# A change to a kernel

A Trainium2 kernel in Tile. Each change is traced through the code before it is run; then its result is given, and at the end why.

## The inputs

From the reference program:

~~~python
kernel_name = 'mk_flamingo_gated_d2_seqx_r4_61b352'
~~~

The reference program's inputs, by name, type and shape:

~~~text
x: float32 [4, 512, 512]
ctx_1024: float32 [4, 512, 256]
g_xattn: float32 [2]
g_ffn: float32 [2]
L0_xattn_Wq: float32 [128, 256]
L0_xattn_bq: float32 [128]
L0_xattn_Wk: float32 [128, 256]
L0_xattn_bk: float32 [128]
L0_ffn_pweight: float32 [512, 512, 4]
L0_ffn_nweight: float32 [512, 512, 4]
L0_ffn_exps: float32 [4]
L0_ffn_bexps: float32 [4]
L0_ffn_mask_weight: float32 [4]
L0_ffn_scale: float32 [1]
L0_ffn_pbias: float32 [512, 4]
L0_ffn_nbias: float32 [512, 4]
L0_ffn_biasscale: float32 [1]
L1_xattn_Wq: float32 [512, 2048]
L1_xattn_Wk: float32 [256, 2048]
L1_xattn_Wv: float32 [256, 2048]
L1_xattn_Wo: float32 [2048, 512]
L1_xattn_gq: float32 [128]
L1_xattn_gk: float32 [128]
L1_ffn_topk_idx: int32 [2, 256, 4]
L1_ffn_topk_weight: float32 [2, 256, 4]
L1_ffn_gate_weight: float32 [16, 352, 512]
L1_ffn_up_weight: float32 [16, 352, 512]
L1_ffn_down_weight: float32 [16, 512, 352]
~~~

## The kernel

This version passes the check below. Parts that the changes do not touch are left out, as marked.

~~~python
import heapq
from contextlib import ExitStack
import concourse.bass as bass
import concourse.tile as tile
from concourse import mybir
from concourse.masks import make_identity
from concourse._compat import with_exitstack
F32 = mybir.dt.float32
I32 = mybir.dt.int32
AF = mybir.ActivationFunctionType
ALU = mybir.AluOpType
AX = mybir.AxisListType
P = 128
NB = 4
S = 512
DM = 512
CD = 256
D = 128
H = 16
G = 2
NG = H // G
NE = 16
FF = 352
TOPK = 4
NBITS = 4
NC = S // P
KC = DM // P
CC = CD // P
FCH = [(0, 128), (128, 128), (256, 96)]
NSLOT = 2 * NE - 1
SPILL = 1
TB = 32
NT = P // TB
EPS = 1e-5
STEP = float(2**NBITS - 1)
MAGIC = 12582912.0
SMALL = {}
_at = 0
for _name, _n in (
    ("g_xattn", 2), ("g_ffn", 2), ("exps", NBITS), ("bexps", NBITS), ("mask", NBITS),
    ("scale", 1), ("biasscale", 1), ("bq", 1), ("bk", 1), ("gq", 1), ("gk", 1),
    ("pbias", KC * NBITS), ("nbias", KC * NBITS), ("topw", NC * TOPK),
):
    SMALL[_name] = (_at, _at + _n)
    _at += _n
NSMALL = _at
@with_exitstack
def tile_gated_decoder(
    ctx: ExitStack,
    tc: tile.TileContext,
    x_d: bass.AP,
    ctxT_d: bass.AP,
    small_d: bass.AP,
    topi_d: bass.AP,
    wq0_d: bass.AP,
    wk0_d: bass.AP,
    pw_d: bass.AP,
    nw_d: bass.AP,
    wq1_d: bass.AP,
    wk1_d: bass.AP,
    wv1_d: bass.AP,
    wo1_d: bass.AP,
    gate_d: bass.AP,
    up_d: bass.AP,
    down_d: bass.AP,
    out_d: bass.AP,
):
    nc = tc.nc
    const = ctx.enter_context(tc.tile_pool(name="const", bufs=1))
    work = ctx.enter_context(tc.tile_pool(name="work", bufs=2))
    tiny = ctx.enter_context(tc.tile_pool(name="tiny", bufs=8))
    psum = ctx.enter_context(tc.tile_pool(name="psum", bufs=2, space=bass.MemoryType.PSUM))
    dram = ctx.enter_context(tc.tile_pool(name="dram", bufs=1, space=bass.MemoryType.DRAM))
    layer0 = ExitStack()
    pool0 = layer0.enter_context(tc.tile_pool(name="layer0", bufs=2))
    def ps(tag, bufs):
        return psum.tile([P, 512], F32, tag=tag, bufs=bufs, name=tag)
    def ps_a():
        return ps("psA", 3)
    def ps_s():
        return ps("psS", 2)
    def ps_t():
        return ps("psT", 2)
    def ps_o():
        return ps("psO", 1)
    def big():
        return work.tile([P, 4, 512], F32, tag="big", bufs=2, name="big")
    def lnt():
        return work.tile([P, KC, S], F32, tag="lnT", bufs=2, name="lnT")
    def row(tag, bufs):
        return work.tile([P, 512], F32, tag=tag, bufs=bufs, name=tag)
    def col(n, tag):
        return tiny.tile([P, n], F32, tag=tag, name=tag)
    x_sb = const.tile([P, NB * NC, DM], F32, name="x_sb")
    ctxT_v = ctxT_d.rearrange("(c p) t -> p c t", p=P)
    x_v = x_d.rearrange("(t p) d -> p t d", p=P)
    out_v = out_d.rearrange("(t p) d -> p t d", p=P)
    ctxs = {}
    def load_ctx(b):
        t = work.tile([P, CC, S], F32, tag="ctx", name="ctx")
        for c in range(CC):
            nc.sync.dma_start(t[:, c, :], ctxT_v[:, c, b * S : (b + 1) * S])
        ctxs[b] = t
    def load_x(b):
        nc.sync.dma_start(x_sb[:, b * NC : (b + 1) * NC, :], x_v[:, b * NC : (b + 1) * NC, :])
    wq0 = const.tile([P, CC, D], F32, name="wq0")
    nc.sync.dma_start(wq0, wq0_d.rearrange("(c p) d -> p c d", p=P))
    load_ctx(0)
    wk0 = const.tile([P, CC, D], F32, name="wk0")
    nc.sync.dma_start(wk0, wk0_d.rearrange("(c p) d -> p c d", p=P))
    small = const.tile([P, NSMALL], F32, name="small")
    nc.sync.dma_start(small, small_d)
    load_x(0)
    load_ctx(1)
    topi = const.tile([P, NC * TOPK], I32, name="topi")
    ident = const.tile([P, P], F32, name="ident")
    make_identity(nc, ident)
    ones = const.tile([P, P], F32, name="ones")
    nc.gpsimd.memset(ones, 1.0)
    mhalf = const.tile([P, 16], F32, name="mhalf")
    nc.gpsimd.memset(mhalf, -0.5)
    same = const.tile([P, P], F32, name="same")
    nc.vector.tensor_reduce(
        same.rearrange("p (a r) -> p r a", r=TB)[:, :, 0],
        ident.rearrange("p (a r) -> p r a", r=TB), AX.X, ALU.add,
    )
    for a in range(1, P // TB):
        nc.vector.tensor_copy(same[:, a * TB : (a + 1) * TB], same[:, 0:TB])
    mine = const.tile([P, G * S // TB], F32, name="mine")
    nc.vector.tensor_reduce(
        mine[:, 0 : P // TB], ident.rearrange("p (a r) -> p a r", r=TB), AX.X, ALU.add
    )
    for c in range(1, G * NC):
        nc.vector.tensor_copy(mine[:, c * (P // TB) : (c + 1) * (P // TB)], mine[:, 0 : P // TB])
    def sm(name):
        lo, hi = SMALL[name]
        return small[:, lo:hi]
    tg = const.tile([P, 4], F32, name="tg")
    nc.scalar.activation(tg, small[:, 0:4], AF.Tanh)
    gqk = const.tile([P, 1], F32, name="gqk")
    nc.vector.tensor_scalar(gqk, sm("gq"), sm("gk"), float(D) ** -0.5, ALU.mult, ALU.mult)
    def rsqrt(out, v, n):
        nc.gpsimd.tensor_tensor(out, v, mhalf[:, :n], ALU.pow)
    def layernorm_rows(b):
        mv = tiny.tile([P, NC, 2], F32, tag="mv", name="mv")
        for c in range(NC):
            st = col(6, "st")
            nc.vector.bn_stats(st, x_sb[:, b * NC + c, :])
            nc.vector.bn_aggr(mv[:, c, :], st)
        ve = col(NC, "ve")
        nc.vector.tensor_scalar(ve, mv[:, :, 1], EPS, None, ALU.add)
        rs = col(NC, "rs")
        rsqrt(rs, ve, NC)
        return mv, rs
    def normalised(b, c, mv, rs):
        xn = row("xn", 2)
        nc.vector.tensor_scalar(
            xn, x_sb[:, b * NC + c, :], mv[:, c, 0:1], rs[:, c : c + 1], ALU.subtract, ALU.mult
        )
        return xn
    def layernorm_T(b):
        t = lnt()
        mv, rs = layernorm_rows(b)
        for c in range(NC):
            xn = normalised(b, c, mv, rs)
            pt = ps_t()
            for k in range(KC):
                nc.tensor.transpose(pt[:, k * P : (k + 1) * P], xn[:, k * P : (k + 1) * P], ident)
            nc.scalar.copy(
                t[:, :, c * P : (c + 1) * P], pt.rearrange("p (k q) -> p k q", k=KC)
            )
        return t
    def softmax(sc, scale=None):
        nmax = col(1, "nmax")
        nc.vector.tensor_reduce(nmax, sc, AX.X, ALU.max, negate=True)
        if scale is not None:
            sb = col(1, "sb")
            nc.vector.tensor_tensor(sb, nmax, scale, ALU.mult)
            nmax = sb
        e = row("prob", 3)
        den = col(1, "den")
        nc.scalar.activation(
            e, sc, AF.Exp, bias=nmax, scale=1.0 if scale is None else scale, accum_out=den
        )
        rden = col(1, "rden")
        nc.vector.reciprocal(rden, den)
        nc.vector.tensor_scalar(e, e, rden, None, ALU.mult)
        return e
    def transpose_probs(e, dst, c):
        pt = ps_t()
        for k in range(4):
            nc.tensor.transpose(pt[:, k * P : (k + 1) * P], e[:, k * P : (k + 1) * P], ident)
        src = pt.rearrange("p (k q) -> p k q", k=4)
        if c % 2:
            nc.scalar.copy(dst[:, :, c * P : (c + 1) * P], src)
        else:
            nc.vector.tensor_copy(dst[:, :, c * P : (c + 1) * P], src)
    def turn_probs(e, tP, c):
        nc.vector.transpose(tP[:, :, c, :], e.rearrange("p (j r) -> p j r", r=TB))
    def move_probs(tP):
        pT = work.tile([P, NT, NC, P], F32, tag="big", bufs=2, name="big")
        for g in range(NT):
            for t in range(NT):
                nc.sync.dma_start(
                    pT[t * TB : (t + 1) * TB, g].rearrange("r j q -> r (j q)"),
                    tP[g * TB : (g + 1) * TB, t * NC : (t + 1) * NC].rearrange("r j c q -> r (j c q)"),
                )
        return pT
    def add_to_x(t, src, gate):
        nc.vector.scalar_tensor_tensor(x_sb[:, t, :], src, gate, x_sb[:, t, :], ALU.mult, ALU.add)
    def l0_scores(b):
        qk = []
        for w, bias in ((wq0, sm("bq")), (wk0, sm("bk"))):
            pp = ps_a()
            for c in range(CC):
                nc.tensor.matmul(
                    pp, w[:, c, :], ctxs[b][:, c, :], start=(c == 0), stop=(c == CC - 1)
                )
            t = row("qT", 3)
            nc.scalar.activation(t, pp, AF.Identity, bias=bias)
            qk.append(t)
        es = []
        for c in range(NC):
            sc = ps_s()
            nc.tensor.matmul(sc, qk[0][:, c * P : (c + 1) * P], qk[1], start=True, stop=True)
            es.append(softmax(sc))
        return es
    def l0_apply(b, es):
        lx = layernorm_T(b)
        at = big()
        for c in range(NC):
            transpose_probs(es[c], at, c)
        for c in range(NC):
            pp = ps_a()
            for k in range(KC):
                nc.tensor.matmul(
                    pp, lx[:, k, c * P : (c + 1) * P], at[:, k, :], start=(k == 0), stop=(k == KC - 1)
                )
            add_to_x(b * NC + c, pp, tg[:, 0:1])
    em = const.tile([P, NBITS], F32, name="em")
    nc.scalar.activation(em, sm("mask"), AF.Tanh, scale=0.5)
    nc.vector.tensor_scalar(em, em, 1.0, 0.25, ALU.add, ALU.mult)
    nc.vector.tensor_tensor(em, em, sm("exps"), ALU.mult)
    nc.vector.tensor_scalar(em, em, sm("scale"), None, ALU.mult)
    w0 = work.tile([P, KC, DM], F32, tag="tP", bufs=2, name="w0")
    pw_v = pw_d.rearrange("(c p) n o -> c p n o", p=P)
    nw_v = nw_d.rearrange("(c p) n o -> c p n o", p=P)
    HB = NBITS // 2
    def load_bits(i):
        c, n = divmod(i, 2)
        pw = pool0.tile([P, HB, DM], F32, tag="pw", name="pw")
        nw = pool0.tile([P, HB, DM], F32, tag="nw", name="nw")
        nc.sync.dma_start(pw, pw_v[c, :, n * HB : (n + 1) * HB, :])
        nc.sync.dma_start(nw, nw_v[c, :, n * HB : (n + 1) * HB, :])
        return pw, nw
    def weigh_bits(i, pw, nw):
        c, n = divmod(i, 2)
        nc.scalar.activation(pw, pw, AF.Tanh, scale=0.5)
        nc.scalar.activation(nw, nw, AF.Tanh, scale=0.5)
        nc.gpsimd.tensor_tensor(pw, pw, nw, ALU.subtract)
        for j in range(HB):
            bit = n * HB + j
            e = em[:, bit : bit + 1]
            if bit == 0:
                nc.vector.tensor_scalar(w0[:, c, :], pw[:, j, :], e, None, ALU.mult)
            else:
                nc.vector.scalar_tensor_tensor(
                    w0[:, c, :], pw[:, j, :], e, w0[:, c, :], ALU.mult, ALU.add
                )
    bits = {0: load_bits(0)}
    load_x(1)
    bits[1] = load_bits(1)
    for b in range(2, NB):
        load_x(b)
    nc.sync.dma_start(topi, topi_d)
    es = l0_scores(0)
    for b in range(NB):
        load_ctx((b + 2) % NB)
        nxt = l0_scores(b + 1) if b + 1 < NB else None
        l0_apply(b, es)
        es = nxt
        for i in (2 * b, 2 * b + 1):
            weigh_bits(i, *bits[i])
            if i + 2 < 2 * KC:
                bits[i + 2] = load_bits(i + 2)
    def bcast(ap, shape):
        return ap.to_broadcast(shape)
    tw = const.tile([P, NC * TOPK], F32, name="tw")
    nc.vector.tensor_scalar(tw, sm("topw"), tg[:, 3:4], 0.5, ALU.mult, ALU.mult)
    posi = const.tile([P, TOPK, NC], I32, name="posi")
    rowi = const.tile([P, NSLOT], I32, name="rowi")
    wrow = const.tile([P, KC + len(FCH), NE], I32, name="wrow")
    over = const.tile([P, 1], I32, name="over")
    list_d = dram.tile([NSLOT * P, 1], I32, name="list_d")
    xn_d = dram.tile([S, DM], F32, name="xn_d")
    y_d = dram.tile([NSLOT * P, DM], F32, name="y_d")
    more_d = dram.tile([NSLOT * P, DM], F32, name="more_d")
    def route():
        def small_tile(shape, tag, dtype=F32):
            return pool0.tile(shape, dtype, tag=tag, bufs=1, name=tag)
        CE = [P, NC, NE]
        lower = small_tile([P, P], "lower")
        nc.gpsimd.affine_select(
            lower, ones, [[1, P]], ALU.is_gt, 0.0, base=0, channel_multiplier=-1
        )
        ei = small_tile([P, NE], "ei", I32)
        nc.gpsimd.iota(ei, [[1, NE]], base=0, channel_multiplier=0)
        ef = small_tile([P, NE], "ef")
        nc.vector.tensor_copy(ef, ei)
        toki = small_tile([P, NC], "toki", I32)
        nc.gpsimd.iota(toki, [[P, NC]], base=0, channel_multiplier=1)
        parti = small_tile([P, 1], "parti", I32)
        nc.gpsimd.iota(parti, [[0, 1]], base=0, channel_multiplier=1)
        partf = small_tile([P, 1], "partf")
        nc.vector.tensor_copy(partf, parti)
        zero = row("xg", 1)
        nc.gpsimd.memset(zero, 0.0)
        blank = y_d[(NE + SPILL) * P :, :].rearrange("(s p) d -> p s d", p=P)
        nc.gpsimd.dma_start(blank, zero.unsqueeze(1).broadcast_to([P, NSLOT - NE - SPILL, DM]))
        none = small_tile([P, NSLOT], "none", I32)
        nc.gpsimd.memset(none, 0)
        nc.gpsimd.dma_start(list_d.rearrange("(p b) o -> p (b o)", p=P), none)
        idx = small_tile([P, NC * TOPK], "idx")
# ... lines 324 to 369 left out
        nc.vector.tensor_tensor(jump, jump, isover, ALU.mult)
        nc.vector.tensor_tensor(jump, jump, blk, ALU.subtract)
        nc.vector.tensor_tensor(jump, jump, ef_b, ALU.add)
        pos = small_tile(CE, "pos")
        nc.vector.scalar_tensor_tensor(
            pos.rearrange("p c e -> p (c e)"), jump.rearrange("p c e -> p (c e)"), float(P),
            rank.rearrange("p c e -> p (c e)"), ALU.mult, ALU.add,
        )
        posf = small_tile([P, TOPK, NC], "posf")
        for k in range(TOPK):
            nc.vector.tensor_tensor(hit[:, k], hit[:, k], pos, ALU.mult)
            nc.vector.tensor_reduce(posf[:, k], hit[:, k], AX.X, ALU.add)
        nc.vector.tensor_copy(posi, posf)
        KE = [P, NE, NE]
        cmp = row("xgT", 1)[:, 0 : NE * NE].rearrange("p (k e) -> p k e", e=NE)
        nc.vector.tensor_tensor(
            cmp, upto.unsqueeze(1).broadcast_to(KE), ef.unsqueeze(2).broadcast_to(KE), ALU.is_le
        )
        oe = small_tile([P, NE], "oe")
        nc.vector.tensor_reduce(oe, cmp, AX.X, ALU.add)
        nc.vector.tensor_scalar(oe, oe, float(NE - 1), None, ALU.min)
        oer = small_tile([P, KC + len(FCH), NE], "oer")
        for k in range(KC + len(FCH)):
            size, at = (DM, k * P) if k < KC else (FF, (k - KC) * P)
            nc.vector.tensor_scalar(oer[:, k], oe, float(size), partf, ALU.mult, ALU.add)
            nc.vector.tensor_scalar(oer[:, k], oer[:, k], float(at), None, ALU.add)
        nc.vector.tensor_copy(wrow, oer)
        for k in range(TOPK):
            for c in range(NC):
                nc.gpsimd.indirect_dma_start(
                    out=list_d[:, :],
                    out_offset=bass.IndirectOffsetOnAxis(ap=posi[:, k, c : c + 1], axis=0),
                    in_=toki[:, c : c + 1],
                    in_offset=None,
                )
        nc.gpsimd.dma_start(rowi, list_d.rearrange("(b p) o -> p (b o)", p=P))
    db = const.tile([P, KC, NBITS], F32, name="db")
    dbf = db.rearrange("p c n -> p (c n)")
    nc.vector.tensor_tensor(dbf, sm("pbias"), sm("nbias"), ALU.subtract)
    bcol = const.tile([P, KC], F32, name="bcol")
    lo = SMALL["bexps"][0]
    nc.vector.tensor_scalar(bcol, db[:, :, 0], small[:, lo : lo + 1], None, ALU.mult)
    for n in range(1, NBITS):
        nc.vector.scalar_tensor_tensor(
            bcol, db[:, :, n], small[:, lo + n : lo + n + 1], bcol, ALU.mult, ALU.add
        )
    nc.vector.tensor_scalar(bcol, bcol, -1.0, 1.0, ALU.max, ALU.min)
    nc.vector.tensor_scalar(bcol, bcol, STEP, None, ALU.mult)
    nc.vector.tensor_scalar(bcol, bcol, MAGIC, None, ALU.add)
    nc.vector.tensor_scalar(bcol, bcol, MAGIC, None, ALU.subtract)
    nc.vector.tensor_scalar(bcol, bcol, 1.0 / STEP, sm("biasscale"), ALU.mult, ALU.mult)
    nc.vector.tensor_scalar(bcol, bcol, tg[:, 2:3], None, ALU.mult)
    pb = ps_o()
    for c in range(KC):
        bb = tiny.tile([P, P], F32, tag="bb", bufs=2, name="bb")
        nc.vector.tensor_scalar(bb, ones, bcol[:, c : c + 1], None, ALU.mult)
        nc.tensor.matmul(pb[:, c * P : (c + 1) * P], bb, ident, start=True, stop=True)
    brow = row("y", 2)
    nc.vector.tensor_copy(brow, pb)
    def linear(b, lx, chunks):
        for c in chunks:
            t = b * NC + c
            nc.gpsimd.tensor_tensor(x_sb[:, t, :], x_sb[:, t, :], brow, ALU.add)
            pp = ps_a()
            for k in range(KC):
                nc.tensor.matmul(
                    pp, lx[:, k, c * P : (c + 1) * P], w0[:, k, :], start=(k == 0), stop=(k == KC - 1)
                )
            add_to_x(t, pp, tg[:, 2:3])
    for b in range(NB - 1):
        if b == 2:
            route()
        if b < NB - 2:
            linear(b, layernorm_T(b), range(NC))
    lx1 = {}
    wq_v = wq1_d.rearrange("(c p) n -> p c n", p=P)
    wk_v = wk1_d.rearrange("(c p) n -> p c n", p=P)
    wv_v = wv1_d.rearrange("(c p) n -> p c n", p=P)
    wo_v = wo1_d.rearrange("(h p) n -> p h n", p=P)
    GD = G * D
    groups = [(b, g) for b in range(NB) for g in range(NG)]
    wq_of, wkv_of, wo_of = {}, {}, {}
    q_of, sq_of, rq_of, kn_of, k_of, v_of, o_of = {}, {}, {}, {}, {}, {}, {}
    turned, moved, ends = {}, {}, {}
    n_heads = G * len(groups)
    def cols(m):
        g = groups[m][1]
        return slice(g * GD, (g + 1) * GD)
    def load_wkv(m):
        t = work.tile([P, CC, 2, GD], F32, tag="wkv", name="wkv")
        nc.sync.dma_start(t[:, :, 0, :], wk_v[:, :, cols(m)])
        nc.sync.dma_start(t[:, :, 1, :], wv_v[:, :, cols(m)])
        wkv_of[m] = t
    def load_wq(m):
        t = work.tile([P, KC, GD], F32, tag="wq", name="wq")
        nc.sync.dma_start(t, wq_v[:, :, cols(m)])
        wq_of[m] = t
    def load_wo(m):
        g = groups[m][1]
        t = work.tile([P, G, DM], F32, tag="wo", name="wo")
        nc.sync.dma_start(t, wo_v[:, g * G : (g + 1) * G, :])
        wo_of[m] = t
    clock, pending, serial = [0], [], iter(range(1 << 30))
    def later(n, f):
        heapq.heappush(pending, (clock[0] + n, next(serial), f))
    def tick(n=1):
        clock[0] += n
        while pending and pending[0][0] <= clock[0]:
            heapq.heappop(pending)[2]()
    def keys_values(m, chunks):
        b, wkv = groups[m][0], wkv_of[m]
        if m not in v_of:
            kn_of[m] = work.tile([P, NC, GD], F32, tag="kn", bufs=1, name="kn")
            v_of[m] = work.tile([P, NC, GD], F32, tag="v", bufs=3, name="v")
        kn, v = kn_of[m], v_of[m]
        def copies(c, pp):
            nc.scalar.copy(kn[:, c, :], pp[:, 0:GD])
            nc.scalar.copy(v[:, c, :], pp[:, GD : 2 * GD])
        for c in chunks:
            pp = ps_a()
            for k in range(CC):
                nc.tensor.matmul(
                    pp,
                    ctxs[b][:, k, c * P : (c + 1) * P],
                    wkv[:, k, :, :].rearrange("p a n -> p (a n)"),
                    start=(k == 0),
                    stop=(k == CC - 1),
                )
                tick()
            later(1, lambda c=c, pp=pp: copies(c, pp))
        if chunks[-1] < NC - 1:
            return
        st = {}
        def squares():
            st["sq"] = work.tile([P, NC, GD], F32, tag="sq", bufs=1, name="ksq")
            nc.scalar.activation(st["sq"], kn, AF.Square)
        def scale():
            kss = col(NC * G, "kss")
            nc.vector.tensor_reduce(
                kss, st["sq"].rearrange("p c (h d) -> p (c h) d", h=G), AX.X, ALU.add
            )
            nc.vector.tensor_scalar(kss, kss, 1.0 / D, EPS, ALU.mult, ALU.add)
            rk = col(NC * G, "rk")
            rsqrt(rk, kss, NC * G)
            kn_v = kn.rearrange("p c (h d) -> p c h d", h=G)
# ... lines 515 to 519 left out
        def turn():
            st["tK"] = work.tile([P, NT, G, NC, TB], F32, tag="tK", bufs=1, name="tK")
            for c in range(NC):
                nc.vector.transpose(
                    st["tK"][:, :, :, c, :].rearrange("p j h q -> p h j q"),
                    kn[:, c, :].rearrange("p (h j r) -> p h j r", h=G, r=TB),
                )
        def put_out():
            st["k_d"] = dram.tile([NT, TB, NT, G * P], F32, tag="k_d", bufs=2, name="k_d")
            nc.scalar.dma_start(
                st["k_d"].rearrange("t r j q -> (t r) (j q)"),
                st["tK"].rearrange("p j h c q -> p (j h c q)"),
            )
        def take_in():
            kT = work.tile([P, NT, G, P], F32, tag="kT", name="kT")
            for j in range(NT):
                nc.scalar.dma_start(
                    kT[j * TB : (j + 1) * TB].rearrange("r t h q -> r t (h q)"),
                    st["k_d"][:, :, j, :].rearrange("t r q -> r t q"),
                )
            k_of[m] = kT
# ... lines 541 to 545 left out
    def queries(m, h):
        b, wq = groups[m][0], wq_of[m]
        if h == 0:
            sq_of[m] = work.tile([P, G, S], F32, tag="sq", bufs=1, name="sq")
            q_of[m] = []
        sq = sq_of[m]
        pp = ps_a()
        for k in range(KC):
            nc.tensor.matmul(
                pp, wq[:, k, h * D : (h + 1) * D], lx1[b][:, k, :], start=(k == 0), stop=(k == KC - 1)
            )
            tick()
        def copies():
            nc.scalar.activation(sq[:, h, :], pp, AF.Square)
            qT = row("qT", 3)
            nc.scalar.activation(qT, pp, AF.Identity, scale=gqk)
            q_of[m].append(qT)
        later(1, copies)
        if h < G - 1:
            return
        n = G * S // TB
        st = {}
        def part():
            st["part"] = col(n, "part")
            nc.vector.tensor_reduce(
                st["part"], sq.rearrange("p h (j r) -> p (h j) r", r=TB), AX.X, ALU.add,
                apply_transpose=True,
            )
        def total():
            st["pq"] = ps_t()
            nc.tensor.matmul(st["pq"][:, 0:n], same, st["part"], start=True, stop=True)
        def scale():
            own = col(n, "own")
            nc.vector.tensor_tensor(own, st["pq"][:, 0:n], mine, ALU.mult)
            v = col(G * NC, "qss")
            nc.vector.tensor_reduce(v, own.rearrange("p (c a) -> p c a", a=NT), AX.X, ALU.add)
            nc.vector.tensor_scalar(v, v, 1.0 / D, EPS, ALU.mult, ALU.add)
            rq_of[m] = col(G * NC, "rq")
            rsqrt(rq_of[m], v, G * NC)
        later(2, part)
        later(8, total)
        later(9, scale)
    def scores(i, c):
        m, h = divmod(i, G)
        sc = ps_s()
# ... lines 591 to 593 left out
        st = {}
        def top():
            scale = rq_of[m][:, h * NC + c : h * NC + c + 1]
            nmax = col(1, "nmax")
            nc.vector.tensor_reduce(nmax, sc, AX.X, ALU.max, negate=True)
            sb = col(1, "sb")
            nc.vector.tensor_tensor(sb, nmax, scale, ALU.mult)
            st["e"] = row("prob", 3)
            st["den"] = col(1, "den")
            e, x = st["e"], sc
            if i == n_heads - 1:
                e = e.rearrange("p (k t r) -> p k t r", k=NC, r=TB)
                x = sc.rearrange("p (t k r) -> p k t r", t=NT, r=TB)
            nc.scalar.activation(e, x, AF.Exp, bias=sb, scale=scale, accum_out=st["den"])
        def share():
            rden = col(1, "rden")
            nc.vector.reciprocal(rden, st["den"])
            nc.vector.tensor_scalar(st["e"], st["e"], rden, None, ALU.mult)
        def turn():
            if i == n_heads - 1:
                ends[c] = st["e"]
                return
            if c == 0:
                turned[i] = work.tile([P, S // TB, NC, TB], F32, tag="tP", bufs=2, name="tP")
            turn_probs(st["e"], turned[i], c)
            if c == NC - 1:
                moved[i] = move_probs(turned.pop(i))
# ... lines 621 to 624 left out
    def values(i):
        m, h = divmod(i, G)
        if h == 0:
            o_of[m] = work.tile([P, G, S], F32, tag="oT", name="oT")
        v, oT, pT = v_of[m], o_of[m], moved.pop(i)
        po = ps_o()
        for k in range(NC):
# ... lines 632 to 634 left out
            tick()
        def copy():
            nc.scalar.copy(
                oT[:, h, :].rearrange("p (c g r) -> p c g r", c=NC, r=TB),
                po.rearrange("p (g c r) -> p c g r", c=NC, r=TB),
            )
        later(0, copy)
    def end_turn(c):
        if c == 0:
            ends["pT"] = big()
        e, pt = ends.pop(c), ps_t()
        for k in range(NC):
            nc.tensor.transpose(pt[:, k * P : (k + 1) * P], e[:, k * P : (k + 1) * P], ident)
        tick(0.5)
        dst = ends["pT"][:, :, c * P : (c + 1) * P]
        copy = nc.scalar.copy if c % 2 else nc.vector.tensor_copy
        later(0, lambda: copy(dst, pt.rearrange("p (k q) -> p k q", k=NC)))
    def end_values(c):
        m, h = divmod(n_heads - 1, G)
        po = ps_a()
        for k in range(NC):
            nc.tensor.matmul(
                po[:, 0:P], v_of[m][:, k, h * D : (h + 1) * D],
                ends["pT"][:, k, c * P : (c + 1) * P], start=(k == 0), stop=(k == NC - 1),
            )
        tick(1)
        later(0, lambda: nc.scalar.copy(o_of[m][:, h, c * P : (c + 1) * P], po[:, 0:P]))
    def project(m, chunks):
        b, g = groups[m]
        oT, wo = o_of[m], wo_of[m]
        def add(t, pp):
            add_to_x(t, pp, tg[:, 1:2])
            if g == NG - 1 and b > 0:
                nc.sync.dma_start(out_v[:, t, :], x_sb[:, t, :])
# ... lines 669 to 679 left out
    def moe_rows():
        stats = {}
        def chunk(c):
            xn = normalised(0, c, *stats[0])
            later(1, lambda: nc.sync.dma_start(xn_d[c * P : (c + 1) * P, :], xn))
        return [lambda: stats.update({0: layernorm_rows(0)})] + [
            lambda c=c: chunk(c) for c in range(NC)
        ]
    def gather(out, table, k, s):
        nc.gpsimd.indirect_dma_start(
            out=out,
            out_offset=None,
            in_=table,
            in_offset=bass.IndirectOffsetOnAxis(
                ap=wrow[: out.shape[0], k, s - NE : s - NE + 1], axis=0
            ),
        )
    def load_hidden(s):
        gu = moe.tile([P, 2, KC, FF], F32, tag="gu", name="gu")
        if s < NE:
            nc.sync.dma_start(gu[:, 0], gate_d[s].rearrange("(c p) n -> p c n", p=P))
            nc.sync.dma_start(gu[:, 1], up_d[s].rearrange("(c p) n -> p c n", p=P))
        else:
            for k in range(KC):
                gather(gu[:, 0, k, :], gate_v, k, s)
                gather(gu[:, 1, k, :], up_v, k, s)
        blocks.setdefault(s, {})["gu"] = gu
    def load_down(s):
        dn = moe.tile([P, len(FCH), DM], F32, tag="dn", name="dn")
        if s < NE:
            nc.sync.dma_start(dn[:, 0:2, :], down_d[s, 0:256, :].rearrange("(c p) n -> p c n", p=P))
            nc.sync.dma_start(dn[:96, 2, :], down_d[s, 256:352, :])
        else:
            for f, (_, n) in enumerate(FCH):
                gather(dn[:n, f, :], down_v, KC + f, s)
        blocks.setdefault(s, {})["dn"] = dn
    def load_rows(s):
        xg = row("xg", 1)
        nc.gpsimd.indirect_dma_start(
            out=xg,
            out_offset=None,
            in_=xn_d[:, :],
            in_offset=bass.IndirectOffsetOnAxis(ap=rowi[:, s : s + 1], axis=0),
        )
        blocks.setdefault(s, {})["xg"] = xg
    def rows_T(st):
        pt = ps_t()
        for k in range(KC):
            nc.tensor.transpose(pt[:, k * P : (k + 1) * P], st["xg"][:, k * P : (k + 1) * P], ident)
        st["xgT"] = row("xgT", 1)
        nc.scalar.copy(st["xgT"], pt)
    def hidden(st, a):
        st[a] = ps_a()
        for k in range(KC):
            nc.tensor.matmul(
                st[a][:, :FF], st["xgT"][:, k * P : (k + 1) * P], st["gu"][:, a, k, :],
                start=(k == 0), stop=(k == KC - 1),
            )
            tick(0.7)
    def gate(st):
        hh = moe.tile([P, FF], F32, tag="hh", name="hh")
        nc.scalar.activation(hh, st[0][:, :FF], AF.Tanh, scale=0.5)
        nc.vector.scalar_tensor_tensor(hh, hh, 1.0, st[0][:, :FF], ALU.add, ALU.mult)
        st["hh"] = hh
    def gated(st):
        nc.vector.tensor_tensor(st["hh"], st["hh"], st[1][:, :FF], ALU.mult)
    def hidden_T(st):
        pt = ps_t()
        for f, (lo, n) in enumerate(FCH):
            nc.tensor.transpose(pt[:n, f * P : (f + 1) * P], st["hh"][:, lo : lo + n], ident)
        hT = moe.tile([P, len(FCH) * P], F32, tag="hT", name="hT")
        nc.scalar.copy(hT[:, 0 : 2 * P], pt[:, 0 : 2 * P])
        nc.scalar.copy(hT[:96, 2 * P :], pt[:96, 2 * P : 3 * P])
        st["hT"] = hT
    def down(st):
        st["py"] = ps_a()
        for f, (_, n) in enumerate(FCH):
            nc.tensor.matmul(
                st["py"], st["hT"][:n, f * P : (f + 1) * P], st["dn"][:n, f, :],
                start=(f == 0), stop=(f == len(FCH) - 1),
            )
            tick()
    def keep_rows(s, st, table):
        y = row("y", 2)
        nc.vector.tensor_copy(y, st["py"])
        nc.sync.dma_start(table[s * P : (s + 1) * P, :], y)
# ... lines 766 to 794 left out
    def rows_of(table, c, k):
        yg = row("y", 2)
        nc.gpsimd.indirect_dma_start(
            out=yg,
            out_offset=None,
            in_=table[:, :],
            in_offset=bass.IndirectOffsetOnAxis(ap=posi[:, k, c : c + 1], axis=0),
        )
        return yg
    def add_row(c, k):
        yg = rows_of(y_d, c, k)
        def add():
            add_to_x(c, yg, tw[:, c * TOPK + k : c * TOPK + k + 1])
            if k == TOPK - 1:
                nc.sync.dma_start(out_v[:, c, :], x_sb[:, c, :])
        later(10, add)
    n_over, blocks = [], {}
    def count_over():
        n_over.append(nc.values_load(over[0:1, 0:1], min_val=0, max_val=NE - 1))
    def block_work(s, then):
        st = lambda: blocks[s]
# ... lines 816 to 827 left out
    def next_rows(b):
        t = lnt()
        mv, rs = layernorm_rows(b)
        lx1[b] = t
        return [lambda c=c: rows_chunk(t, b, c, mv, rs) for c in range(NC)]
    def rows_chunk(t, b, c, mv, rs):
        xn = normalised(b, c, mv, rs)
        pt = ps_t()
        def turn():
            for k in range(KC):
                nc.tensor.transpose(pt[:, k * P : (k + 1) * P], xn[:, k * P : (k + 1) * P], ident)
        later(3, turn)
        later(4, lambda: nc.scalar.copy(
            t[:, :, c * P : (c + 1) * P], pt.rearrange("p (k q) -> p k q", k=KC)
        ))
    extra = {}
    def put(i, quarter, *fs):
        extra.setdefault((i, quarter), []).extend(fs)
    first = (NG + 3) * G
    last = first + 2 * (NE + SPILL)
    order = list(range(NE, NE + SPILL)) + list(range(NE))
# ... lines 849 to 853 left out
    for j, s in enumerate(order):
        for (i, quarter), fs in block_work(s, order[j + 1] if s != order[-1] else None).items():
            put(first + 2 * j + i, quarter, *fs)
    put(last, 3, count_over)
    for c in range(NC):
        for k in range(TOPK):
            put(last + 1 + c, k, lambda c=c, k=k: add_row(c, k))
    for b in range(1, NB):
        i = (b - 1) * NG * G + NG
        chunks = []
        put(i, 3, lambda b=b, chunks=chunks: chunks.extend(next_rows(b)))
        for c in range(NC):
            put(i + 1 + c, 3, lambda c=c, chunks=chunks: chunks[c]())
        if b > 1:
            put(i, 3, lambda b=b: load_ctx(b))
    n, M = G * len(groups), len(groups)
    lxs = [layernorm_T(b) for b in (NB - 2, NB - 1)]
    load_wkv(0)
    load_wq(0)
    load_wkv(1)
    load_wq(1)
    load_wo(0)
    load_wo(1)
    keys_values(0, [0, 1, 2, 3])
    tick(30)
    linear(NB - 2, lxs[0], range(NC))
    lx1[0] = layernorm_T(0)
    keys_values(1, [0, 1, 2, 3])
    tick(30)
    queries(0, 0)
    queries(0, 1)
    tick(30)
    layer0.close()
    moe = ctx.enter_context(tc.tile_pool(name="moe", bufs=1))
    for c in range(NC):
        put(0, c, lambda c=c: linear(NB - 1, lxs[1], [c]))
        put(0, c, lambda: tick(KC))
    def step(i):
        m, h = divmod(i, G)
        pieces = [[], [], [], []]
        if i >= G:
            pieces[0 if i == n - 1 else 2].append(lambda: values(i - G))
        elif h > 0:
            pieces[3].append(lambda: tick(8))
        if i == n - 1:
            pieces[1].append(lambda: project(m - 1, [0, 1]))
            pieces[2] += [lambda: project(m - 1, [2, 3]), lambda: end_turn(0)]
            pieces[3] += [lambda: values(i - 1), lambda: end_turn(1)]
# ... lines 902 to 905 left out
        if h == 0:
            if 0 < m < M - 1:
                pieces[0].append(lambda: keys_values(m + 1, [0, 1]))
                pieces[1].append(lambda: keys_values(m + 1, [2, 3]))
            if m + 2 < M:
                pieces[3].append(lambda: load_wkv(m + 2))
            if m >= 2:
                pieces[3].append(lambda: project(m - 2, [2, 3]))
            if 2 <= m < M:
                pieces[3].append(lambda: later(4, lambda: load_wo(m)))
        elif i < n - 1:
            if m + 1 < M:
# ... lines 918 to 921 left out
            if m >= 1:
                pieces[3].append(lambda: project(m - 1, [0, 1] if m < M else [0, 1, 2, 3]))
        for quarter in range(4):
            if i < n:
                scores(i, quarter)
            for f in pieces[quarter] + extra.get((i, quarter), []):
                f()
    with tc.manual_schedule():
        for i in range(n):
            step(i)
        tick(20)
    spill()
def _arrange(inputs):
    import numpy as np
    a = {k: np.asarray(v) for k, v in inputs.items()}
    def all_partitions(v):
        return np.broadcast_to(v.reshape(1, -1), (P, v.size))
    def on_partitions(v, chunks):
        return v.reshape(chunks, P, -1).transpose(1, 0, 2).reshape(P, -1)
    rep = {
        "g_xattn": a["g_xattn"], "g_ffn": a["g_ffn"], "exps": a["L0_ffn_exps"],
        "bexps": a["L0_ffn_bexps"], "mask": a["L0_ffn_mask_weight"], "scale": a["L0_ffn_scale"],
        "biasscale": a["L0_ffn_biasscale"],
    }
    parts = {k: all_partitions(v) for k, v in rep.items()}
    parts["bq"] = a["L0_xattn_bq"].reshape(P, 1)
    parts["bk"] = a["L0_xattn_bk"].reshape(P, 1)
    parts["gq"] = a["L1_xattn_gq"].reshape(P, 1)
    parts["gk"] = a["L1_xattn_gk"].reshape(P, 1)
    parts["pbias"] = on_partitions(a["L0_ffn_pbias"], KC)
    parts["nbias"] = on_partitions(a["L0_ffn_nbias"], KC)
    parts["topw"] = on_partitions(a["L1_ffn_topk_weight"].reshape(NC * P, TOPK), NC)
    arrays = {
        "x": a["x"].reshape(NB * S, DM),
        "ctxT": a["ctx_1024"].reshape(NB * S, CD).T,
        "small": np.concatenate([parts[k] for k in SMALL], axis=1),
        "topi": on_partitions(a["L1_ffn_topk_idx"].reshape(NC * P, TOPK), NC),
        "wq0": a["L0_xattn_Wq"].T,
        "wk0": a["L0_xattn_Wk"].T,
        "pw": a["L0_ffn_pweight"].transpose(1, 2, 0),
        "nw": a["L0_ffn_nweight"].transpose(1, 2, 0),
        "wq1": a["L1_xattn_Wq"],
        "wk1": a["L1_xattn_Wk"],
# ... lines 965 to 971 left out
def kernel(**inputs):
# ... lines 973 to 976 left out
    for name, a in _arrange(inputs).items():
        arrays[f"in_{name}_dram"] = a
        args.append(
            nc.dram_tensor(
# ... lines 981 to 983 left out
    args.append(nc.dram_tensor("out_0_dram", (NB * S, DM), F32, kind="ExternalOutput").ap())
    with tile.TileContext(nc) as tc:
        tile_gated_decoder(tc, *args)
    r = _run(nc, [arrays], core_ids=[0])
    return r.results[0]["out_0_dram"].reshape(NB, S, DM)
~~~

## The check

Each version is built for the chip and then run in the instruction-level simulator with its race detector on. The run must end, and the outputs must be finite and agree with the reference within bounds. A version can fail by a data race, a semaphore race, a deadlock, NaN or inf, wrong values, a read of memory that it has not written, or a refusal by the build. The simulator fills memory that was never written with NaN and refuses most reads of bytes that still belong to an earlier tile. Tile gives a tile its slot at its first write; tiles of one tag take their slots in the order in which the code first writes them, while other ready work may be reordered; a deadlock over slots is found when the kernel is built.

## Change 1, to the kernel above

~~~diff
--- before.py
+++ after.py
@@ -49,6 +49,7 @@
     ctx: ExitStack,
     tc: tile.TileContext,
     x_d: bass.AP,
+    xT_d: bass.AP,
     ctxT_d: bass.AP,
     small_d: bass.AP,
     topi_d: bass.AP,
@@ -93,6 +94,7 @@
         return tiny.tile([P, n], F32, tag=tag, name=tag)
     x_sb = const.tile([P, NB * NC, DM], F32, name="x_sb")
     ctxT_v = ctxT_d.rearrange("(c p) t -> p c t", p=P)
+    xT_v = xT_d.rearrange("(c p) t -> p c t", p=P)
     x_v = x_d.rearrange("(t p) d -> p t d", p=P)
     out_v = out_d.rearrange("(t p) d -> p t d", p=P)
     ctxs = {}
@@ -101,17 +103,36 @@
         for c in range(CC):
             nc.sync.dma_start(t[:, c, :], ctxT_v[:, c, b * S : (b + 1) * S])
         ctxs[b] = t
+    xTs = {}
+    def load_xT(b):
+        xTs[b] = lnt()
+        nc.sync.dma_start(xTs[b], xT_v[:, :, b * S : (b + 1) * S])
     def load_x(b):
         nc.sync.dma_start(x_sb[:, b * NC : (b + 1) * NC, :], x_v[:, b * NC : (b + 1) * NC, :])
-    wq0 = const.tile([P, CC, D], F32, name="wq0")
+    wk_v = wk1_d.rearrange("(c p) n -> p c n", p=P)
+    wv_v = wv1_d.rearrange("(c p) n -> p c n", p=P)
+    GD = G * D
+    groups = [(b, g) for b in range(NB) for g in range(NG)]
+    wkv_of = {}
+    def cols(m):
+        g = groups[m][1]
+        return slice(g * GD, (g + 1) * GD)
+    def load_wkv(m):
+        t = work.tile([P, CC, 2, GD], F32, tag="wkv", name="wkv")
+        nc.sync.dma_start(t[:, :, 0, :], wk_v[:, :, cols(m)])
+        nc.sync.dma_start(t[:, :, 1, :], wv_v[:, :, cols(m)])
+        wkv_of[m] = t
+    wqk0 = work.tile([P, G, DM], F32, tag="wo", name="wqk0")
+    wq0, wk0 = (wqk0[:, a, 0 : CC * D].rearrange("p (c d) -> p c d", c=CC) for a in (0, 1))
     nc.sync.dma_start(wq0, wq0_d.rearrange("(c p) d -> p c d", p=P))
     load_ctx(0)
-    wk0 = const.tile([P, CC, D], F32, name="wk0")
     nc.sync.dma_start(wk0, wk0_d.rearrange("(c p) d -> p c d", p=P))
     small = const.tile([P, NSMALL], F32, name="small")
     nc.sync.dma_start(small, small_d)
+    load_wkv(0)
+    load_xT(0)
+    load_ctx(1)
     load_x(0)
-    load_ctx(1)
     topi = const.tile([P, NC * TOPK], I32, name="topi")
     ident = const.tile([P, P], F32, name="ident")
     make_identity(nc, ident)
@@ -208,35 +229,83 @@
         return pT
     def add_to_x(t, src, gate):
         nc.vector.scalar_tensor_tensor(x_sb[:, t, :], src, gate, x_sb[:, t, :], ALU.mult, ALU.add)
-    def l0_scores(b):
-        qk = []
-        for w, bias in ((wq0, sm("bq")), (wk0, sm("bk"))):
-            pp = ps_a()
-            for c in range(CC):
-                nc.tensor.matmul(
-                    pp, w[:, c, :], ctxs[b][:, c, :], start=(c == 0), stop=(c == CC - 1)
-                )
-            t = row("qT", 3)
-            nc.scalar.activation(t, pp, AF.Identity, bias=bias)
-            qk.append(t)
-        es = []
-        for c in range(NC):
-            sc = ps_s()
-            nc.tensor.matmul(sc, qk[0][:, c * P : (c + 1) * P], qk[1], start=True, stop=True)
-            es.append(softmax(sc))
-        return es
-    def l0_apply(b, es):
-        lx = layernorm_T(b)
-        at = big()
-        for c in range(NC):
-            transpose_probs(es[c], at, c)
-        for c in range(NC):
-            pp = ps_a()
-            for k in range(KC):
-                nc.tensor.matmul(
-                    pp, lx[:, k, c * P : (c + 1) * P], at[:, k, :], start=(k == 0), stop=(k == KC - 1)
-                )
-            add_to_x(b * NC + c, pp, tg[:, 0:1])
+    clock, pending, serial = [0], [], iter(range(1 << 30))
+    def later(n, f):
+        heapq.heappush(pending, (clock[0] + n, next(serial), f))
+    def tick(n=1):
+        clock[0] += n
+        while pending and pending[0][0] <= clock[0]:
+            heapq.heappop(pending)[2]()
+    qk0, es0, at0, gate0 = {}, {}, {}, {}
+    def l0_heads(b, a):
+        pp = ps_a()
+        for c in range(CC):
+            nc.tensor.matmul(
+                pp, (wq0, wk0)[a][:, c, :], ctxs[b][:, c, :], start=(c == 0), stop=(c == CC - 1)
+            )
+            tick()
+        qk0[b, a] = t = row("qT", 3)
+        later(0, lambda: nc.scalar.activation(t, pp, AF.Identity, bias=sm(("bq", "bk")[a])))
+    def l0_score(b, c):
+        sc = ps_s()
+        nc.tensor.matmul(sc, qk0[b, 0][:, c * P : (c + 1) * P], qk0[b, 1], start=True, stop=True)
+        tick()
+        den = col(1, "den")
+        def top():
+            nmax = col(1, "nmax")
+            nc.vector.tensor_reduce(nmax, sc, AX.X, ALU.max, negate=True)
+            es0[b, c] = row("prob", 3)
+            nc.scalar.activation(es0[b, c], sc, AF.Exp, bias=nmax, accum_out=den)
+        def share():
+            rden = col(1, "rden")
+            nc.vector.reciprocal(rden, den)
+            nc.vector.tensor_scalar(es0[b, c], es0[b, c], rden, None, ALU.mult)
+        later(0, top)
+        later(2, share)
+    def l0_turn(b, c):
+        if c == 0:
+            at0[b] = big()
+        e, pt = es0.pop((b, c)), ps_t()
+        for k in range(KC):
+            nc.tensor.transpose(pt[:, k * P : (k + 1) * P], e[:, k * P : (k + 1) * P], ident)
+        dst = at0[b][:, :, c * P : (c + 1) * P]
+        copy = nc.scalar.copy if c % 2 else nc.vector.tensor_copy
+        later(0, lambda: copy(dst, pt.rearrange("p (k q) -> p k q", k=KC)))
+        tick(0.5)
+    def l0_stats(b):
+        mv = tiny.tile([P, NC, 2], F32, tag="mv", name="mv")
+        def chunk(c):
+            st = col(6, "st")
+            nc.vector.bn_stats(st, x_sb[:, b * NC + c, :])
+            nc.vector.bn_aggr(mv[:, c, :], st)
+            if c < NC - 1:
+                return
+            ve = col(NC, "ve")
+            nc.vector.tensor_scalar(ve, mv[:, :, 1], EPS, None, ALU.add)
+            rs = col(NC, "rs")
+            rsqrt(rs, ve, NC)
+            later(3, lambda: gates(rs))
+        def gates(rs):
+            gate0[b] = gr = col(NC, "gr")
+            nc.vector.tensor_scalar(gr, rs, tg[:, 0:1], None, ALU.mult)
+            gm = col(NC, "gm")
+            nc.vector.scalar_tensor_tensor(gm, mv[:, :, 0], -1.0, gr, ALU.mult, ALU.mult)
+            for c in range(NC):
+                x_c = x_sb[:, b * NC + c, :]
+                later(c, lambda x_c=x_c, c=c: nc.scalar.activation(
+                    x_c, x_c, AF.Identity, bias=gm[:, c : c + 1]
+                ))
+        return [lambda c=c: chunk(c) for c in range(NC)]
+    def l0_apply(b, c, amid):
+        pp = ps_a()
+        for k in range(KC):
+            if k == KC // 2:
+                amid()
+            nc.tensor.matmul(
+                pp, xTs[b][:, k, c * P : (c + 1) * P], at0[b][:, k, :], start=(k == 0), stop=(k == KC - 1)
+            )
+            tick()
+        later(1, lambda: add_to_x(b * NC + c, pp, gate0[b][:, c : c + 1]))
     em = const.tile([P, NBITS], F32, name="em")
     nc.scalar.activation(em, sm("mask"), AF.Tanh, scale=0.5)
     nc.vector.tensor_scalar(em, em, 1.0, 0.25, ALU.add, ALU.mult)
@@ -253,12 +322,10 @@
         nc.sync.dma_start(pw, pw_v[c, :, n * HB : (n + 1) * HB, :])
         nc.sync.dma_start(nw, nw_v[c, :, n * HB : (n + 1) * HB, :])
         return pw, nw
-    def weigh_bits(i, pw, nw):
+    def weigh_bits(i):
         c, n = divmod(i, 2)
-        nc.scalar.activation(pw, pw, AF.Tanh, scale=0.5)
-        nc.scalar.activation(nw, nw, AF.Tanh, scale=0.5)
-        nc.gpsimd.tensor_tensor(pw, pw, nw, ALU.subtract)
-        for j in range(HB):
+        pw, nw = bits[i]
+        def add(j):
             bit = n * HB + j
             e = em[:, bit : bit + 1]
             if bit == 0:
@@ -267,22 +334,60 @@
                 nc.vector.scalar_tensor_tensor(
                     w0[:, c, :], pw[:, j, :], e, w0[:, c, :], ALU.mult, ALU.add
                 )
-    bits = {0: load_bits(0)}
-    load_x(1)
-    bits[1] = load_bits(1)
-    for b in range(2, NB):
-        load_x(b)
-    nc.sync.dma_start(topi, topi_d)
-    es = l0_scores(0)
-    for b in range(NB):
-        load_ctx((b + 2) % NB)
-        nxt = l0_scores(b + 1) if b + 1 < NB else None
-        l0_apply(b, es)
-        es = nxt
-        for i in (2 * b, 2 * b + 1):
-            weigh_bits(i, *bits[i])
+        def more():
             if i + 2 < 2 * KC:
                 bits[i + 2] = load_bits(i + 2)
+        later(0, lambda: nc.scalar.activation(pw, pw, AF.Tanh, scale=0.5))
+        later(3, lambda: nc.scalar.activation(nw, nw, AF.Tanh, scale=0.5))
+        later(4, lambda: nc.gpsimd.tensor_tensor(pw, pw, nw, ALU.subtract))
+        later(10, lambda: add(0))
+        later(12, lambda: add(1))
+        later(13, more)
+    bits = {0: load_bits(0)}
+    load_xT(1)
+    def layer0_attention():
+        load_wkv(1)
+        load_x(1)
+        bits[1] = load_bits(1)
+        load_x(2)
+        load_x(3)
+        nc.sync.dma_start(topi, topi_d)
+        stats = l0_stats(0)
+        l0_heads(0, 0)
+        l0_heads(0, 1)
+        for c in range(NC):
+            keys_values(0, [c])
+            l0_score(0, c)
+            later(4, stats[c])
+            if c > 1:
+                l0_turn(0, c - 2)
+        l0_heads(1, 0)
+        l0_turn(0, 2)
+        l0_heads(1, 1)
+        load_ctx(3)
+        l0_turn(0, 3)
+        keys_values(1, [0, 1, 2, 3])
+        load_ctx(2)
+        for b in range(NB):
+            stats = l0_stats(b + 1) if b + 1 < NB else None
+            for c in range(NC):
+                if c % 2 == 0:
+                    weigh_bits(2 * b + c // 2)
+                l0_apply(b, c, lambda: l0_score(b + 1, c) if b + 1 < NB else None)
+                if b + 1 == NB:
+                    continue
+                later(2, stats[c])
+                if c > 0:
+                    l0_turn(b + 1, c - 1)
+            if b + 2 < NB:
+                load_xT(b + 2)
+                l0_heads(b + 2, 0)
+            if b + 1 < NB:
+                l0_turn(b + 1, NC - 1)
+            if b + 2 < NB:
+                l0_heads(b + 2, 1)
+                load_ctx(b)
+        tick(20)
     def bcast(ap, shape):
         return ap.to_broadcast(shape)
     tw = const.tile([P, NC * TOPK], F32, name="tw")
@@ -403,63 +508,49 @@
                     in_offset=None,
                 )
         nc.gpsimd.dma_start(rowi, list_d.rearrange("(b p) o -> p (b o)", p=P))
-    db = const.tile([P, KC, NBITS], F32, name="db")
-    dbf = db.rearrange("p c n -> p (c n)")
-    nc.vector.tensor_tensor(dbf, sm("pbias"), sm("nbias"), ALU.subtract)
-    bcol = const.tile([P, KC], F32, name="bcol")
-    lo = SMALL["bexps"][0]
-    nc.vector.tensor_scalar(bcol, db[:, :, 0], small[:, lo : lo + 1], None, ALU.mult)
-    for n in range(1, NBITS):
-        nc.vector.scalar_tensor_tensor(
-            bcol, db[:, :, n], small[:, lo + n : lo + n + 1], bcol, ALU.mult, ALU.add
-        )
-    nc.vector.tensor_scalar(bcol, bcol, -1.0, 1.0, ALU.max, ALU.min)
-    nc.vector.tensor_scalar(bcol, bcol, STEP, None, ALU.mult)
-    nc.vector.tensor_scalar(bcol, bcol, MAGIC, None, ALU.add)
-    nc.vector.tensor_scalar(bcol, bcol, MAGIC, None, ALU.subtract)
-    nc.vector.tensor_scalar(bcol, bcol, 1.0 / STEP, sm("biasscale"), ALU.mult, ALU.mult)
-    nc.vector.tensor_scalar(bcol, bcol, tg[:, 2:3], None, ALU.mult)
-    pb = ps_o()
-    for c in range(KC):
-        bb = tiny.tile([P, P], F32, tag="bb", bufs=2, name="bb")
-        nc.vector.tensor_scalar(bb, ones, bcol[:, c : c + 1], None, ALU.mult)
-        nc.tensor.matmul(pb[:, c * P : (c + 1) * P], bb, ident, start=True, stop=True)
-    brow = row("y", 2)
-    nc.vector.tensor_copy(brow, pb)
+    def bias_row():
+        db = const.tile([P, KC, NBITS], F32, name="db")
+        dbf = db.rearrange("p c n -> p (c n)")
+        nc.vector.tensor_tensor(dbf, sm("pbias"), sm("nbias"), ALU.subtract)
+        bcol = const.tile([P, KC], F32, name="bcol")
+        lo = SMALL["bexps"][0]
+        nc.vector.tensor_scalar(bcol, db[:, :, 0], small[:, lo : lo + 1], None, ALU.mult)
+        for n in range(1, NBITS):
+            nc.vector.scalar_tensor_tensor(
+                bcol, db[:, :, n], small[:, lo + n : lo + n + 1], bcol, ALU.mult, ALU.add
+            )
+        nc.vector.tensor_scalar(bcol, bcol, -1.0, 1.0, ALU.max, ALU.min)
+        nc.vector.tensor_scalar(bcol, bcol, STEP, None, ALU.mult)
+        nc.vector.tensor_scalar(bcol, bcol, MAGIC, None, ALU.add)
+        nc.vector.tensor_scalar(bcol, bcol, MAGIC, None, ALU.subtract)
+        nc.vector.tensor_scalar(bcol, bcol, 1.0 / STEP, sm("biasscale"), ALU.mult, ALU.mult)
+        nc.vector.tensor_scalar(bcol, bcol, tg[:, 2:3], None, ALU.mult)
+        pb = ps_o()
+        for c in range(KC):
+            bb = tiny.tile([P, P], F32, tag="bb", bufs=2, name="bb")
+            nc.vector.tensor_scalar(bb, ones, bcol[:, c : c + 1], None, ALU.mult)
+            nc.tensor.matmul(pb[:, c * P : (c + 1) * P], bb, ident, start=True, stop=True)
+        brow = row("y", 2)
+        nc.vector.tensor_copy(brow, pb)
+        return brow
+    brow = []
     def linear(b, lx, chunks):
         for c in chunks:
             t = b * NC + c
-            nc.gpsimd.tensor_tensor(x_sb[:, t, :], x_sb[:, t, :], brow, ALU.add)
+            nc.gpsimd.tensor_tensor(x_sb[:, t, :], x_sb[:, t, :], brow[0], ALU.add)
             pp = ps_a()
             for k in range(KC):
                 nc.tensor.matmul(
                     pp, lx[:, k, c * P : (c + 1) * P], w0[:, k, :], start=(k == 0), stop=(k == KC - 1)
                 )
             add_to_x(t, pp, tg[:, 2:3])
-    for b in range(NB - 1):
-        if b == 2:
-            route()
-        if b < NB - 2:
-            linear(b, layernorm_T(b), range(NC))
     lx1 = {}
     wq_v = wq1_d.rearrange("(c p) n -> p c n", p=P)
-    wk_v = wk1_d.rearrange("(c p) n -> p c n", p=P)
-    wv_v = wv1_d.rearrange("(c p) n -> p c n", p=P)
     wo_v = wo1_d.rearrange("(h p) n -> p h n", p=P)
-    GD = G * D
-    groups = [(b, g) for b in range(NB) for g in range(NG)]
-    wq_of, wkv_of, wo_of = {}, {}, {}
+    wq_of, wo_of = {}, {}
     q_of, sq_of, rq_of, kn_of, k_of, v_of, o_of = {}, {}, {}, {}, {}, {}, {}
     turned, moved, ends = {}, {}, {}
     n_heads = G * len(groups)
-    def cols(m):
-        g = groups[m][1]
-        return slice(g * GD, (g + 1) * GD)
-    def load_wkv(m):
-        t = work.tile([P, CC, 2, GD], F32, tag="wkv", name="wkv")
-        nc.sync.dma_start(t[:, :, 0, :], wk_v[:, :, cols(m)])
-        nc.sync.dma_start(t[:, :, 1, :], wv_v[:, :, cols(m)])
-        wkv_of[m] = t
     def load_wq(m):
         t = work.tile([P, KC, GD], F32, tag="wq", name="wq")
         nc.sync.dma_start(t, wq_v[:, :, cols(m)])
@@ -469,13 +560,6 @@
         t = work.tile([P, G, DM], F32, tag="wo", name="wo")
         nc.sync.dma_start(t, wo_v[:, g * G : (g + 1) * G, :])
         wo_of[m] = t
-    clock, pending, serial = [0], [], iter(range(1 << 30))
-    def later(n, f):
-        heapq.heappush(pending, (clock[0] + n, next(serial), f))
-    def tick(n=1):
-        clock[0] += n
-        while pending and pending[0][0] <= clock[0]:
-            heapq.heappop(pending)[2]()
     def keys_values(m, chunks):
         b, wkv = groups[m][0], wkv_of[m]
         if m not in v_of:
@@ -867,19 +951,19 @@
         if b > 1:
             put(i, 3, lambda b=b: load_ctx(b))
     n, M = G * len(groups), len(groups)
+    with tc.manual_schedule():
+        layer0_attention()
+    brow.append(bias_row())
+    for b in range(NB - 2):
+        linear(b, layernorm_T(b), range(NC))
+    route()
     lxs = [layernorm_T(b) for b in (NB - 2, NB - 1)]
-    load_wkv(0)
     load_wq(0)
-    load_wkv(1)
     load_wq(1)
     load_wo(0)
     load_wo(1)
-    keys_values(0, [0, 1, 2, 3])
-    tick(30)
     linear(NB - 2, lxs[0], range(NC))
     lx1[0] = layernorm_T(0)
-    keys_values(1, [0, 1, 2, 3])
-    tick(30)
     queries(0, 0)
     queries(0, 1)
     tick(30)
@@ -953,6 +1037,7 @@
     parts["topw"] = on_partitions(a["L1_ffn_topk_weight"].reshape(NC * P, TOPK), NC)
     arrays = {
         "x": a["x"].reshape(NB * S, DM),
+        "xT": a["x"].reshape(NB * S, DM).T,
         "ctxT": a["ctx_1024"].reshape(NB * S, CD).T,
         "small": np.concatenate([parts[k] for k in SMALL], axis=1),
         "topi": on_partitions(a["L1_ffn_topk_idx"].reshape(NC * P, TOPK), NC),
~~~

### Trace

1. The hunks in order:
- The signature gains `xT_d`, with a view `xT_v`.
- `load_xT` loads into tag "lnT" (2 slots of [P,4,512]). `load_wkv`, `cols`, `groups` and the wk/wv views move up. `wq0`/`wk0` become slices of one "wo" tile. `load_wkv(0)`, `load_xT(0)` and `load_ctx(1)` are issued early.
- `l0_scores`/`l0_apply` are replaced by ticked pieces: `l0_heads` (psA, "qT"), `l0_score` (psS, "prob", "den"), `l0_turn` (psT, "big"), `l0_stats` (mv, rs, gr, gm, `x_sb`) and `l0_apply` (psA, `x_sb`). `clock/later/tick` move up.
- `weigh_bits` is deferred by ticks, and its reload happens at +13.
- `layer0_attention` interleaves these with `keys_values(0..1)`.
- The bias row becomes `bias_row()`, and `brow` becomes a list.
- The tail runs layer 0 in `tc.manual_schedule()`, then bias, `linear`, `route` and the old tail without its two `keys_values` calls.
- `_arrange` gains "xT".

2. Algebra. The old result is x + g * LN(x) @ at, with `at[d, i] = prob[i, d]`, and LN(x) = rs*(x - mean) with no affine term. Rows of prob sum to 1, so LN(x)@at = rs*(x@at) - rs*mean. New: `gr` = rs*tanh(g); `gm` = (mean * -1.0) * gr; `x_c` gets `bias=gm[:, c]` by Identity; then `add_to_x(..., pp, gate0[b][:, c : c + 1])` adds gr*(x@at). The operands `xTs[b][:, k, c*P..]` (features on partitions, 128 tokens) and `at0[b][:, k, :]` have the old shapes. Equal up to fp32 rounding. xT holds the original x, which is what layer 0 attends to.

3. Could statistics see an already changed `x_sb`? Changes to batch b come only from `gates` and from the adds. `gates` is pushed after chunk 3 of that batch's statistics, and the adds are checked in steps 4 and 5. Batch 3 is the tight one, done below.

4. Clock by hand. Heads (0,0) end at 2 and heads (0,1) at 4. The first Identity is popped at 3, the second at 5 inside `keys_values(0,[0])`, before `l0_score(0,0)` reads both qT.
   - c=0: score tick 7, top0 due 7, share0 due 9, stats0 due 11.
   - c=1: top0 at 8, share0 at 9; score tick 10; top1 due 10, share1 due 12.
   - c=2: top1 at 11, share1 at 12; score tick 13; `l0_turn(0,0)` after share0; clock 13.5, top2 emitted.
   - c=3: 14.5 and 15.5 (share2); score tick 16.5; `l0_turn(0,1)`, clock 17, top3 emitted. e3 takes e0's slot of the three "prob" slots, after e0's transposes.
   - heads (1,0) to 19 (share3 at 19); turn(0,2) 19.5; heads (1,1) to 21.5 (stats3 at 20.5, gates due 23.5); turn(0,3) 22, after share3. `keys_values(1)` runs 22 to 30. gates at 24 set `gate0[0]`.
   No `es0.pop` precedes its share, which would otherwise raise KeyError.

5. Loop over b. b=0 runs 30 to 56: applies of 5 ticks with the nested score, 0.5 per turn, 4 for heads. Does `gate0[1]` exist at the first add of b=1? stats3 is due 53 and popped at 53.5; gates are due 56.5 and popped at 57; the first add is after 61. Yes. b=1 runs 56 to 82.
   b=2 has no heads and runs 82 to 104. There stats3 of batch 3 is due 105. In b=3, tick 105 emits stats3, gates are due 108 and popped at the fourth tick (108); `l0_apply(3,0)` pushes its add, due at 109. `gate0[3]` is set one tick ahead, and all four statistics precede every change.
   Last turn in b=2: `l0_score(3,3)` at k==2 pushes share at t+2; the k=2 and k=3 ticks reach t+2, so share precedes `l0_turn(3,3)`. Its copy is emitted by that turn's tick(0.5), before `l0_apply(3,0)`.

6. `bits[i]` is read at call time. weigh(0) at 30 gives `more` at 43; weigh(1) at 40.5 gives 53.5 or the next tick; weigh(2) is called at 56, weigh(3) at 66.5. weigh(4) at 82, weigh(5) at 92.5, whose `more` is due 105.5; weigh(6) at 104 needs `bits[6]` from 95; weigh(7) at 112 needs `bits[7]`, loaded at 106. For c=3 the order is adds at 114 and 116, then 122 and 124, so bit 0 initialises first. The final `tick(20)` runs 120 to 140 and drains them. The slots of pw/nw: the reload at +13 follows the adds at +10 and +12.

7. Slots under program order.
   - qT (3): the fourth, heads (1,1), reuses qk0[0,0], finished at score(0,3). Later heads (b+2) come after all scores (b+1).
   - psS (2): each `top` is emitted before the next-but-one score. psT (2): every turn emits its copy. psA (3): each reader is emitted one or two ticks after its last matmul, so at most two are outstanding.
   - "big" (2): at0[2] is first written in b=1, after all applies of batch 0. "lnT" (2): `load_xT(2)` follows the applies of batch 0; later `layernorm_T` tiles follow those of batches 2 and 3.
   - "ctx" (2): `load_ctx(3)` comes while ctx0 is still needed by `keys_values(1)` (group 1 is batch 0), but ctx1 was last read by heads (1,1), already emitted. Slots come from a free pool, so ctx1's slot serves. `load_ctx(2)` follows `keys_values(1)`. Then `load_ctx(0)` after heads (2,1), and `load_ctx(1)` after heads (3,1). The surviving entries are ctx0 and ctx1, the same as before.
   - "wo" (2): wqk0 is dead after heads (3,1); load_wo(0) and load_wo(1) come later. Reads touch only the two loaded 256-column halves.

8. "kn" has one slot. Does `keys_values(1)` write its kn while readers of kn 0 are still to be emitted? The last chunk of group 0 pushes its tasks at 15.5; group 1's first copies are due 25. So `turn` of group 0 is emitted before them if its offset is at most about 9.5 ticks. The `later(...)` offsets in `keys_values` are left out. The removed code gave `tick(30)` here. If `turn` came later, the ACT copy would wait on a Vector transpose emitted after it, a slot deadlock at build if that transpose, or Vector work ahead of it, waits on ACT work behind the copy. The same concerns "sq" and "tK", though there the two groups are 14.5 ticks apart in like stages. Open; nothing printed settles it. The printed query chain is part at 2, total at 8, scale at 9, which suggests a comparable scale.

9. Space and names. wq0 and wk0 leave const (4 KiB per partition); gr and gm add eight small slots each. No growth. The "xT" position in `arrays` matches the signature. `keys_values`, `brow` and `wkv_of` exist when `layer0_attention()` is called. `brow[0]` is appended before the first `linear`. `bias_row` runs before `linear`, with `route` still after batches 0 and 1 and before `layer0.close()`.

10. Operands. The bias `gm[:, c : c + 1]` is a [P,1] SBUF scalar on ScalarE, and `gr` is a per-partition scalar on VectorE with one PSUM input, as PSUM permits. GpSimd touches only SBUF in the subtract and in `pow`. DMA touches no PSUM.

11. Weighing. Every printed order closes, including the tight `gate0[3]` (108 against 109) and share(3,3). The remaining risk is the hidden offset of kn's `turn`, which would show as a deadlock at build. The riskiest new access is `gate0[b]` in the deferred add, closed by gates being due three ticks after stats3. The forecast is a pass, with deadlock as the likeliest alternative.

Verdict before the run: it passes the check (chance of passing: 77 in 100).

### Result

The version passed the check.

## Why change 1 passed

A near version read memory that it had not written, or went out of bounds:

~~~text
RuntimeError: Attempt to read data for sbuf tensor big_686 (id: 158) accessed memory that's potentially conflicting with
  - big_380 (line 88, id: 88)
~~~

From that version to this one:

~~~diff
--- before.py
+++ after.py
@@ -269,8 +269,8 @@
         for k in range(KC):
             nc.tensor.transpose(pt[:, k * P : (k + 1) * P], e[:, k * P : (k + 1) * P], ident)
-        tick(0.5)
         dst = at0[b][:, :, c * P : (c + 1) * P]
         copy = nc.scalar.copy if c % 2 else nc.vector.tensor_copy
         later(0, lambda: copy(dst, pt.rearrange("p (k q) -> p k q", k=KC)))
+        tick(0.5)
     def l0_stats(b):
         mv = tiny.tile([P, NC, 2], F32, tag="mv", name="mv")
~~~

The easiest place to break is the last turn of batch 3. `l0_turn(3, 3)` is followed by no `l0_heads`, because `b + 2 < NB` fails at b=2. Next come `weigh_bits(6)`, which only queues work, and `l0_apply(3, 0)`. Its k=0 matmul reads all 512 columns of `at0[3][:, 0, :]` before any tick. Columns 384 to 511 come from the deferred copy.

Here `later(0, ...)` stands before `tick(0.5)`. The copy is queued at 103.5, due at once, and that tick reaches 104, so it is emitted first.

In the near version the tick came first. The copy was queued at 104 and waited for the next tick, which follows the k=0 matmul. The last turns of batches 0 to 2 were saved by a tick in between: `l0_heads` or `keys_values(1, ...)`.

The message fits. `big_686` is likely `at0[3]` and `big_380` likely `at0[1]`, the tile two back in a two-slot tag; it names neither. The rule, that most reads of bytes that still belong to an earlier tile are refused, comes from the check's description, and the message shows this read refused; the order comes from the code. On a chip that matmul would likely have taken stale columns (not run).

The trace in hindsight. Step 5 decided it: "Its copy is emitted by that turn's tick(0.5), before `l0_apply(3,0)`", exactly what the near version lacked. Its clock recounts: b=2 ends at 104, gates popped at 108, first add of batch 3 due at 109.

Step 9 is false in "wq0 and wk0 leave const (4 KiB per partition)": each is CC * D * 4 = 1024 bytes, so 2 KiB leave. The space conclusion did not depend on it.

Step 8 rested on left-out offsets in `keys_values`, with a guess from the query chain. The pass settles that no slot deadlock arises on "kn", "sq" or "tK".

To carry over. Where a kernel defers emission by a software clock under manual scheduling, check for each deferred write that a tick reaching its due time stands between queuing it and the first read. Do this above all on the last trip, where conditional work that supplied the ticks drops out.
